# Reopening the logits accumulators between groups: ScalarE refill of PSUM replaces the conditional TensorE matmuls

A Trainium2 kernel in raw Bass, reviewed for correctness before it was run.

## The reference

~~~python
import numpy as np
import jax
import jax.numpy as jnp
def _softmax(x, axis=-1):
    return jax.nn.softmax(x, axis=axis)
def _gelu(x):
    return jax.nn.gelu(x, approximate=True)
def _silu(x):
    return jax.nn.silu(x)
def _sigmoid(x):
    return jax.nn.sigmoid(x)
def _layernorm(x, axis=-1, eps=1e-05):
    m = jnp.mean(x, axis=axis, keepdims=True)
    v = jnp.var(x, axis=axis, keepdims=True)
    return (x - m) / jnp.sqrt(v + eps)
def _scatter_add(tgt, idx, src, axis=0):
    return tgt.at[idx].add(src)
def _segment_sum(src, seg, n):
    return jax.ops.segment_sum(src, seg, n)
kernel_name = 'mk_rec_standalone_d1_rec_r8_b4fa67'
def setup_inputs(seed: int=0):
    np.random.seed(seed)
    _w = jnp.asarray
    def _rec_inputs():
        import jax
        import jax.numpy as jnp
        _rk = jax.random.key(seed)
        r_x = -9.29491e-05 + 1.00016 * jax.random.normal(jax.random.fold_in(_rk, 1), (2048, 39, 64), jnp.float32)
        return r_x
    r_x = _rec_inputs()
    def _L0_rec_setup():
        import jax, jax.numpy as jnp
        import numpy as np
        key = jax.random.key(seed)
        ks = jax.random.split(key, 4)
        B, F, D, A = (256, 39, 64, 64)
        x = jax.random.normal(ks[0], (B, F, D), dtype=jnp.float32)
        W_w = jax.random.normal(ks[1], (D, A), dtype=jnp.float32) * (1.0 / np.sqrt(D))
        b_w = jnp.zeros((A,), dtype=jnp.float32)
        W_h = jax.random.normal(ks[2], (A,), dtype=jnp.float32) * (1.0 / np.sqrt(A))
        b_h = jnp.zeros((1,), dtype=jnp.float32)
        W_p = jax.random.normal(ks[3], (D, 1), dtype=jnp.float32) * (1.0 / np.sqrt(D))
        b_p = jnp.zeros((1,), dtype=jnp.float32)
        return {'x': x, 'W_w': W_w, 'b_w': b_w, 'W_h': W_h, 'b_h': b_h, 'W_p': W_p, 'b_p': b_p}
    _L0_rec_all = _L0_rec_setup()
    _L0_rec_in = {k: v for k, v in _L0_rec_all.items() if k in ('W_w', 'b_w', 'W_h', 'b_h', 'W_p', 'b_p')}
    del _L0_rec_all
    return {'r_x': r_x, 'L0_rec_W_w': _L0_rec_in['W_w'], 'L0_rec_b_w': _L0_rec_in['b_w'], 'L0_rec_W_h': _L0_rec_in['W_h'], 'L0_rec_b_h': _L0_rec_in['b_h'], 'L0_rec_W_p': _L0_rec_in['W_p'], 'L0_rec_b_p': _L0_rec_in['b_p']}
def reference(r_x, L0_rec_W_w, L0_rec_b_w, L0_rec_W_h, L0_rec_b_h, L0_rec_W_p, L0_rec_b_p):
    import jax
    import jax.numpy as jnp
    def _L0_rec_ref(x, W_w, b_w, W_h, b_h, W_p, b_p):
        import jax, jax.numpy as jnp
        import numpy as np
        B, F, D = x.shape
        row, col = np.triu_indices(F, k=1)
        ip = x[:, row, :] * x[:, col, :]
        hidden = jax.nn.relu(jnp.einsum('bpd,da->bpa', ip, W_w) + b_w)
        logits = jnp.einsum('bpa,a->bp', hidden, W_h) + b_h[0]
        a = jax.nn.softmax(logits, axis=1)[:, :, None]
        pooled = jnp.sum(a * ip, axis=1)
        return pooled @ W_p + b_p
    y = _L0_rec_ref(r_x, L0_rec_W_w, L0_rec_b_w, L0_rec_W_h, L0_rec_b_h, L0_rec_W_p, L0_rec_b_p)
    return y
_drawn_inputs = setup_inputs
def setup_inputs(seed=0):
    import zlib
    import numpy as np
    out = dict(_drawn_inputs(seed))
    spreads = {'L0_rec_b_w': (0.0, 0.1)}
    factors = {}
    for name, (base, spread) in spreads.items():
        noise = np.random.default_rng([zlib.crc32(name.encode()), seed]).standard_normal(out[name].shape)
        drawn = base * np.exp(spread * noise) if base else spread * noise
        out[name] = jnp.asarray(drawn.astype(out[name].dtype))
    for name, factor in factors.items():
        out[name] = (out[name] * factor).astype(out[name].dtype)
    return out
~~~

## The kernel before

This version passed the check below.

~~~python
import concourse.bass as bass
from concourse import mybir
from contextlib import ExitStack
def bass_pairwise_attention_pooling(
    nc: bass.Bass,
    x: bass.AP,
    w_hidden: bass.AP,
    b_hidden: bass.AP,
    w_logit: bass.AP,
    b_logit: bass.AP,
    w_out: bass.AP,
    b_out: bass.AP,
    y: bass.AP,
):
    fp32 = mybir.dt.float32
    ALU = mybir.AluOpType
    ACT = mybir.ActivationFunctionType
    AX = mybir.AxisListType
    BATCHES, FIELDS, D = x.shape
    A = w_hidden.shape[1]
    P = 2 * D
    assert P == 128 and A == D and FIELDS % 2 == 1
    HALF = BATCHES // 2
    OFFSETS = FIELDS // 2
    PAIRS = FIELDS * OFFSETS
    WIDE = FIELDS + OFFSETS
    QUADS = 4
    STEPS = HALF // QUADS
    GROUP_STEPS = P // 2 // QUADS
    GROUPS = STEPS // GROUP_STEPS
    BLOCK_STEPS = 4
    BLOCKS = STEPS // BLOCK_STEPS
    GROUP_BLOCKS = GROUP_STEPS // BLOCK_STEPS
    ROW_DUOS = BLOCK_STEPS * QUADS // 2
    BLOCK_DUOS = 2 * ROW_DUOS
    ROWS = D + FIELDS
    TILE = 32
    LINE = 2 * TILE
    assert D == 2 * TILE and FIELDS >= TILE and WIDE <= LINE
    FIRST_FIELD = FIELDS - TILE
    PIECES = ((FIRST_FIELD, TILE), (0, FIRST_FIELD))
    assert GROUP_BLOCKS == 4
    BANK = 512
    HCOLS = (PAIRS + 1) // 2
    THIRDS = 3
    CHUNKS = THIRDS * BLOCK_STEPS
    ITEMS = CHUNKS + 1
    CROSS_AT = 2
    CHUNK = 2 * PAIRS // THIRDS
    XCOLS = ROW_DUOS * FIELDS
    LOWEST = -3.0e38
    assert XCOLS <= BANK and CHUNK <= BANK and CHUNK * THIRDS == 2 * PAIRS
    SLOTS = (1, 0, 1, 0, 2, 0, 1, 2, 0, 1, 0, 2)
    GRAM_SLOT = 2
    HELD = 7
    def place(item):
        return CROSS_AT if item == "gram" else item + (item >= CROSS_AT)
    def slot_of(item):
        return GRAM_SLOT if item == "gram" else SLOTS[item]
    def reads_before(item, v):
        others = [place(other) for other in (*range(CHUNKS), "gram") if slot_of(other) == slot_of(item)]
        same = [at for at in others if at < place(item)]
        if same:
            return ITEMS * v + max(same) + 1
        if isinstance(v, int) and v == 0:
            return None
        return ITEMS * (v - 1) + max(others) + 1
    FIRST_X = ((0, slice(0, ROW_DUOS), 2), (0, slice(ROW_DUOS, 2 * ROW_DUOS), 0), (1, slice(0, 2 * ROW_DUOS), 2))
    first_x_dram = x.rearrange("(v u b) f d -> u f v b d", v=BLOCKS, u=2)
    x_rows_dram = x.rearrange("(v p h) f (e d) -> h e f v p d", v=BLOCKS, h=2, e=2)
    gram = nc.dram_tensor("gram", [BATCHES, FIELDS, WIDE], fp32, kind="Internal").ap()
    gram_blocks = gram.rearrange("(v u p h) i w -> h u i v p w", h=2, v=BLOCKS, u=2)
    gram_rows = gram.rearrange("(t q h) i w -> h q t (i w)", h=2, q=QUADS)
    y_rows_dram = y.rearrange("(g c) o -> g (c o)", g=GROUPS)
    ctx = ExitStack()
    with ctx:
        def sb(name, shape, dt=fp32):
            return ctx.enter_context(nc.sbuf_tensor(name, shape, dt))
        def ps(name, shape):
            return ctx.enter_context(nc.psum_tensor(name, shape, fp32))
        def sem(name):
            return ctx.enter_context(nc.semaphore(name))
        w_tiles = sb("w_tiles", [P, P])
        b_col = sb("b_col", [P, 1])
        wp_col = sb("wp_col", [P, 1])
        bh_col = sb("bh_col", [P, 1])
        bp_col = sb("bp_col", [P, 1])
        head_cols = sb("head_cols", [P, 2, TILE + GROUP_STEPS - 1])
        head_w = sb("head_w", [P, BLOCK_STEPS, 2, TILE])
        ident = sb("ident", [P, P])
        first_x_rows = sb("first_x_rows", [ROWS, 2 * ROW_DUOS, D])
        x_rows = sb("x_rows", [P, BLOCK_DUOS, 2, TILE])
        x_wide = sb("x_wide", [P, BLOCK_DUOS, LINE])
        x_scaled = sb("x_scaled", [P, BLOCK_DUOS, FIELDS])
        prod = sb("prod", [P, BLOCK_STEPS, QUADS * PAIRS])
        hidden = sb("hidden", [P, BLOCK_STEPS, 2, 2 * PAIRS])
        gram_out = sb("gram_out", [P, 2, 2, ROW_DUOS, WIDE])
        values = sb("values", [P, 2 * HCOLS])
        neg_max = sb("neg_max", [P, 1])
        exp_bias = sb("exp_bias", [P, 1])
        logits_copy = sb("logits_copy", [P, 2, HCOLS])
        exps = sb("exps", [P, 2, HCOLS])
        weighted = sb("weighted", [P, 2 * HCOLS])
        exp_sum = sb("exp_sum", [P, 1])
        pooled = sb("pooled", [P, 1])
        inv_sum = sb("inv_sum", [P, 1])
        y_all = sb("y_all", [P, GROUPS])
        y_rows = sb("y_rows", [GROUPS, P])
        z = ps("z", [P, 3, 2, BANK])
        logits = ps("logits", [P, 2, BANK])
        zeroed = sem("zeroed")
        x_rows_zeroed = sem("x_rows_zeroed")
        z_cleared = sem("z_cleared")
        w_loaded = sem("w_loaded")
        head_cols_loaded = sem("head_cols_loaded")
        b_col_loaded = sem("b_col_loaded")
        wp_col_loaded = sem("wp_col_loaded")
        scalars_loaded = sem("scalars_loaded")
        head_w_ready = sem("head_w_ready")
        ident_ready = sem("ident_ready")
        first_x_loaded = [sem(f"first_x_loaded{i}") for i in range(3)]
        x_loaded = sem("x_loaded")
        x_cols_ready = sem("x_cols_ready")
        x_turned = sem("x_turned")
        x_spread = sem("x_spread")
        act_spread = sem("act_spread")
        x_scaled_ready = sem("x_scaled_ready")
        gram_wrapped = sem("gram_wrapped")
        gram_written = [sem(f"gram_written{i}") for i in range(2)]
        values_loaded = sem("values_loaded")
        first_prod_ready = sem("first_prod_ready")
        prod_ready = sem("prod_ready")
        z_claimed = sem("z_claimed")
        z_ready = sem("z_ready")
        z_read = sem("z_read")
        half_done = sem("half_done")
        logits_done = sem("logits_done")
        logits_opened = sem("logits_opened")
        max_ready = sem("max_ready")
        bias_ready = sem("bias_ready")
        logits_free = sem("logits_free")
        exps_ready = sem("exps_ready")
        pooled_ready = sem("pooled_ready")
        inv_ready = sem("inv_ready")
        y_ready = sem("y_ready")
        y_turned = sem("y_turned")
        y_rows_ready = sem("y_rows_ready")
        y_stored = sem("y_stored")
        N_SCALARS = 2
        GRAM_DMAS = 4
        VALUE_DMAS = 2 * QUADS
        block = ctx.enter_context(nc.Block())
        @block.sync
        def _(sp):
            def load(v):
                if isinstance(v, int) and v == 1:
                    sp.wait_ge(x_rows_zeroed, 1)
                else:
                    sp.wait_ge(x_spread, v + 1)
                for h in range(2):
                    for e in range(2):
                        for j, (first, rows) in enumerate(PIECES):
                            at = h * D + e * TILE
                            sp.dma_start(x_rows[at:at + rows, :, j, :],
                                         x_rows_dram[h, e, first:first + rows, bass.ds(v, 1), :, :]
                                         ).then_inc(x_loaded, 16)
            def write_gram(v, slot):
                sp.wait_ge(gram_wrapped, v + 1)
                for u in range(2):
                    for h in range(2):
                        at = (h ^ u) * D
                        sp.dma_start(gram_blocks[h, u, :, bass.ds(v, 1), :, :],
                                     gram_out[at:at + FIELDS, slot, u, :, :]).then_inc(gram_written[slot], 16)
            def load_values(g):
                if not (isinstance(g, int) and g == 0):
                    sp.wait_ge(pooled_ready, g)
                for written in gram_written:
                    sp.wait_ge(written, 16 * GRAM_DMAS * (GROUP_BLOCKS // 2) * (g + 1))
                for q in range(QUADS):
                    for h in range(2):
                        at = 32 * q + GROUP_STEPS * h
                        first = gram_rows[h, q, bass.ds(GROUP_STEPS * g, GROUP_STEPS), 1:2]
                        bands = bass.AP(first.tensor, first.offset,
                                        [first.ap[0], [WIDE + 1, FIELDS], [1, OFFSETS]])
                        sp.dma_start(values[at:at + GROUP_STEPS, 0:PAIRS].rearrange(
                            "p (i k) -> p i k", k=OFFSETS), bands).then_inc(values_loaded, 16)
            for i, (u, batches, _) in enumerate(FIRST_X):
                sp.dma_start(first_x_rows[u * D:u * D + FIELDS, batches, :],
                             first_x_dram[u, :, 0, batches, :]).then_inc(first_x_loaded[i], 16)
            for h in range(2):
                sp.dma_start(b_col[h * D:(h + 1) * D, :],
                             b_hidden.rearrange("(a o) -> a o", o=1)).then_inc(b_col_loaded, 16)
            for h in range(2):
                sp.dma_start(wp_col[h * D:(h + 1) * D, :], w_out).then_inc(wp_col_loaded, 16)
            sp.wait_ge(zeroed, 1)
            for h in range(2):
                for b in range(2):
                    at = GROUP_STEPS - 1 + GROUP_STEPS * (h ^ b)
                    sp.dma_start(head_cols[h * D:(h + 1) * D, b, at:at + 1],
                                 w_logit.rearrange("(a o) -> a o", o=1)).then_inc(head_cols_loaded, 16)
            for col, scalar in ((bh_col, b_logit), (bp_col, b_out)):
                sp.dma_start(col[:, :],
                             scalar.rearrange("(a o) -> a o", o=1).broadcast_to((P, 1))).then_inc(scalars_loaded, 16)
            load(1)
            def group(g, last=False):
                for m in range(GROUP_BLOCKS):
                    v = GROUP_BLOCKS * g + m
                    write_gram(v, m % 2)
                    if not (last and m >= GROUP_BLOCKS - 2):
                        load(v + 2)
                load_values(g)
            group(0)
            with sp.Fori(1, GROUPS - 1) as g:
                group(g)
            group(GROUPS - 1, last=True)
            sp.wait_ge(y_rows_ready, 1)
            sp.dma_start(y_rows_dram, y_rows[:, :]).then_inc(y_stored, 16)
            sp.wait_ge(y_stored, 16)
        @block.gpsimd
        def _(pool):
            nc.gpsimd.memset(ident[:, :], 0.0).then_inc(ident_ready, 1)
            pool.wait_ge(ident_ready, 1)
            nc.gpsimd.affine_select(out=ident[:, :], in_=ident[:, :], compare_op=ALU.not_equal, fill=1.0, base=0,
                                    pattern=[[-1, P]], channel_multiplier=1).then_inc(ident_ready, 1)
            def place_heads(step):
                pool.wait_ge(logits_done, step - BLOCK_STEPS + 1)
                at = GROUP_STEPS - 1 - step % GROUP_STEPS
                nc.gpsimd.tensor_copy(head_w[:, step % BLOCK_STEPS, :, :],
                                      head_cols[:, :, at:at + TILE]).then_inc(head_w_ready, 1)
            def wrap_gram(v):
                pool.wait_ge(z_read, ITEMS * v + place("gram") + 1)
                rows = gram_out[0:ROWS, v % 2, :, :, :].rearrange("p u d w -> p (u d) w")
                nc.gpsimd.tensor_copy(rows[:, :, FIELDS:WIDE], rows[:, :, 0:OFFSETS]).then_inc(gram_wrapped, 1)
            pool.wait_ge(head_cols_loaded, 16 * 4)
            for step in range(BLOCK_STEPS):
                at = GROUP_STEPS - 1 - step
                nc.gpsimd.tensor_copy(head_w[:, step, :, :], head_cols[:, :, at:at + TILE]).then_inc(head_w_ready, 1)
            wrap_gram(0)
            for step in range(BLOCK_STEPS, STEPS):
                if step % BLOCK_STEPS == BLOCK_STEPS - 1:
                    wrap_gram(step // BLOCK_STEPS)
                place_heads(step)
        @block.vector
        def _(dve):
            nc.vector.memset(head_cols[:, :, :], 0.0).then_inc(zeroed, 1)
            nc.vector.memset(z[TILE:D, GRAM_SLOT, 0, QUADS * FIELDS:XCOLS], 0.0).then_inc(z_cleared, 1)
            nc.vector.memset(x_rows[:, :, 1, :], 0.0).then_inc(x_rows_zeroed, 1)
            nc.vector.memset(values[:, PAIRS:2 * HCOLS], 0.0)
            nc.vector.memset(logits[:, 1, PAIRS - HCOLS:HCOLS], LOWEST).then_inc(logits_free, 1)
            def spread(v):
                dve.wait_ge(x_loaded, 16 * 4 * len(PIECES) * v)
                dve.wait_ge(prod_ready, BLOCK_STEPS * v)
                dve.wait_ge(z_ready, ITEMS * (v - 1) + place("gram") + 1)
                nc.vector.transpose(x_wide[:, :, :].rearrange("p q f -> p (q f)"),
                                    x_rows[:, :, :, :].rearrange("p q j d -> p (q j d)")).then_inc(x_turned, 1)
                dve.wait_ge(x_turned, v)
                nc.vector.tensor_copy(x_wide[:, :, FIELDS:WIDE], x_wide[:, :, 0:OFFSETS]).then_inc(x_spread, 1)
                nc.vector.tensor_scalar(x_scaled[:, :, :], x_wide[:, :, 0:FIELDS], wp_col[:, 0:1], None,
                                        ALU.mult).then_inc(x_scaled_ready, 1)
            def spread_first():
                dve.wait_ge(x_cols_ready, 1)
                cols = z[:, FIRST_X[0][2], 0, 0:QUADS * FIELDS].rearrange("p (q f) -> p q f", f=FIELDS)
                nc.vector.tensor_copy(x_wide[:, 0:QUADS, 0:FIELDS], cols).then_inc(x_spread, 1)
                nc.vector.tensor_copy(x_wide[:, 0:QUADS, FIELDS:WIDE], cols[:, :, 0:OFFSETS]).then_inc(x_spread, 1)
            def multiply(v, i, duos=slice(0, QUADS), ready=prod_ready):
                first, stride, count = QUADS * i + duos.start, duos.step or 1, len(range(QUADS)[duos])
                x0 = x_wide[:, first:first + 1, 0:FIELDS]
                one = bass.AP(x0.tensor, x0.offset, [x0.ap[0], [stride * LINE, count], [1, FIELDS], [0, OFFSETS]])
                x1 = x_wide[:, first:first + 1, 1:1 + FIELDS]
                other = bass.AP(x1.tensor, x1.offset, [x1.ap[0], [stride * LINE, count], [1, FIELDS], [1, OFFSETS]])
                p0 = prod[:, i, PAIRS * duos.start:PAIRS * duos.start + 1]
                out = bass.AP(p0.tensor, p0.offset, [p0.ap[0], [stride * PAIRS, count], [OFFSETS, FIELDS], [1, OFFSETS]])
                if i == 0:
                    dve.wait_ge(x_spread, v + 2)
                if not (isinstance(v, int) and v == 0):
                    dve.wait_ge(z_ready, ITEMS * (v - 1) + place(THIRDS * i + THIRDS - 1) + 1)
                elif i in (1, 2):
                    dve.wait_ge(act_spread, 2 * i)
                nc.vector.tensor_tensor(out, one, other, ALU.mult).then_inc(ready, 1)
            def find_max(g):
                if isinstance(g, int) and g == GROUPS - 1:
                    dve.wait_ge(logits_done, GROUP_STEPS * (g + 1))
                    found = logits[:, :, 0:HCOLS]
                else:
                    dve.wait_ge(logits_free, g + 2)
                    found = logits_copy[:, :, :]
                nc.vector.tensor_reduce(neg_max[:, :], found, AX.XY, ALU.max, negate=True).then_inc(max_ready, 1)
                dve.wait_ge(max_ready, g + 1)
                nc.vector.tensor_scalar(exp_bias[:, :], neg_max[:, :], bh_col[:, 0:1], bh_col[:, 0:1],
                                        ALU.subtract, ALU.add).then_inc(bias_ready, 1)
            def pool_group(g):
                dve.wait_ge(exps_ready, g + 1)
                dve.wait_ge(values_loaded, 16 * VALUE_DMAS * (g + 1))
                nc.vector.tensor_tensor_reduce(out=weighted[:, :], in0=exps[:, :, :].rearrange("p b n -> p (b n)"),
                                               in1=values[:, :], scale=1.0, scalar=0.0,
                                               op0=ALU.mult, op1=ALU.add, accum_out=pooled[:, :]).then_inc(pooled_ready, 1)
                nc.vector.reciprocal(inv_sum[:, :], exp_sum[:, :]).then_inc(inv_ready, 1)
                dve.wait_ge(pooled_ready, g + 1)
                dve.wait_ge(inv_ready, g + 1)
                nc.vector.tensor_scalar(y_all[:, bass.ds(g, 1)], pooled[:, :], inv_sum[:, 0:1], bp_col[:, 0:1],
                                        ALU.mult, ALU.add).then_inc(y_ready, 1)
            def block_work(v, to_max=None, to_pool=None, more=True):
                multiply(v, 0)
                if to_max is not None:
                    find_max(to_max)
                multiply(v, 1)
                multiply(v, 2)
                if to_pool is not None:
                    pool_group(to_pool)
                multiply(v, 3)
                if more:
                    spread(v + 1)
            def group(g):
                block_work(GROUP_BLOCKS * g + 1, to_max=g - 1)
                block_work(GROUP_BLOCKS * g + 2, to_pool=g - 1)
                block_work(GROUP_BLOCKS * g + 3)
                block_work(GROUP_BLOCKS * g + 4)
            spread_first()
            multiply(0, 0, slice(0, QUADS, 2), first_prod_ready)
            multiply(0, 0, slice(1, QUADS, 2))
            for i in range(1, BLOCK_STEPS):
                multiply(0, i)
            dve.wait_ge(wp_col_loaded, 16 * 2)
            spread(1)
            dve.wait_ge(scalars_loaded, 16 * N_SCALARS)
            for v in range(1, GROUP_BLOCKS + 1):
                block_work(v)
            with dve.Fori(1, GROUPS - 1) as g:
                group(g)
            block_work(BLOCKS - 3, to_max=GROUPS - 2)
            block_work(BLOCKS - 2, to_pool=GROUPS - 2)
            block_work(BLOCKS - 1, more=False)
            find_max(GROUPS - 1)
            pool_group(GROUPS - 1)
            dve.wait_ge(y_turned, 1)
            nc.vector.tensor_copy(y_rows[:, :].rearrange("g (t e) -> g t e", t=GROUP_STEPS),
                                  z[0:GROUPS, 0, 0, 0:P].rearrange("g (e t) -> g t e", t=GROUP_STEPS)
                                  ).then_inc(y_rows_ready, 1)
        @block.scalar
        def _(act):
            def spread_rest():
                for i, (u, batches, slot) in enumerate(FIRST_X[1:]):
                    first, end = batches.start // 2, batches.stop // 2
                    act.wait_ge(x_cols_ready, i + 2)
                    cols = z[:, slot, u, first * FIELDS:end * FIELDS].rearrange("p (q f) -> p q f", f=FIELDS)
                    wide = x_wide[:, ROW_DUOS * u + first:ROW_DUOS * u + end, :]
                    nc.scalar.copy(wide[:, :, 0:FIELDS], cols).then_inc(act_spread, 1)
                    nc.scalar.copy(wide[:, :, FIELDS:WIDE], cols[:, :, 0:OFFSETS]).then_inc(act_spread, 1)
            def rectify(v, j):
                i, k = j // THIRDS, j % THIRDS
                if k == 0 and not (isinstance(v, int) and v == 0):
                    act.wait_ge(logits_done, BLOCK_STEPS * (v - 1) + i + 1)
                act.wait_ge(z_ready, ITEMS * v + place(j) + 1)
                nc.scalar.activation(hidden[:, i, :, CHUNK * k:CHUNK * (k + 1)], z[:, slot_of(j), :, 0:CHUNK],
                                     ACT.Relu, bias=b_col[:, 0:1]).then_inc(z_read, 1)
            def copy_gram(v, slot, writes):
                act.wait_ge(z_ready, ITEMS * v + place("gram") + 1)
                if not (isinstance(writes, int) and writes == 0):
                    act.wait_ge(gram_written[slot], 16 * GRAM_DMAS * writes)
                nc.scalar.copy(gram_out[0:ROWS, slot, :, :, 0:FIELDS],
                               z[0:ROWS, GRAM_SLOT, :, 0:XCOLS].rearrange("p u (d f) -> p u d f", f=FIELDS)
                               ).then_inc(z_read, 1)
            def copy_logits(g):
                act.wait_ge(logits_opened, g + 2)
                if not (isinstance(g, int) and g == 0):
                    act.wait_ge(exps_ready, g)
                nc.scalar.copy(logits_copy[:, :, :], logits[:, :, 0:HCOLS]).then_inc(logits_free, 1)
            def exponentials(g, taken):
                act.wait_ge(bias_ready, g + 1)
                if not (isinstance(g, int) and g == 0):
                    act.wait_ge(pooled_ready, g)
                    act.wait_ge(inv_ready, g)
                nc.scalar.activation(exps[:, :, :], taken, ACT.Exp, bias=exp_bias[:, 0:1],
                                     accum_out=exp_sum[:, :]).then_inc(exps_ready, 1)
            def block_work(v, slot, writes, to_copy=None, to_exp=None):
                for j in range(CHUNKS):
                    rectify(v, j)
                    if j == CROSS_AT - 1:
                        copy_gram(v, slot, writes)
                    if j == 4 and to_copy is not None:
                        copy_logits(to_copy)
                    if j == 9 and to_exp is not None:
                        exponentials(to_exp, logits_copy[:, :, :])
            for h in range(2):
                for c in range(2):
                    act.dma_start(w_tiles[h * D:(h + 1) * D, c * A:(c + 1) * A], w_hidden).then_inc(w_loaded, 16)
            spread_rest()
            act.wait_ge(x_spread, 2)
            act.wait_ge(act_spread, 4)
            act.wait_ge(wp_col_loaded, 16 * 2)
            nc.scalar.mul(x_scaled[:, :, :], x_wide[:, :, 0:FIELDS], wp_col[:, 0:1]).then_inc(x_scaled_ready, 1)
            act.wait_ge(b_col_loaded, 16 * 2)
            block_work(0, 0, 0)
            block_work(1, 1, 0)
            block_work(2, 0, 1)
            block_work(3, 1, 1)
            with act.Fori(1, GROUPS - 1) as g:
                for m in range(GROUP_BLOCKS):
                    block_work(GROUP_BLOCKS * g + m, m % 2, GROUP_BLOCKS // 2 * g + m // 2,
                               to_copy=g - 1 if m == 0 else None, to_exp=g - 1 if m == 1 else None)
            for m in range(GROUP_BLOCKS):
                v = BLOCKS - GROUP_BLOCKS + m
                block_work(v, m % 2, v // 2, to_copy=GROUPS - 2 if m == 0 else None,
                           to_exp=GROUPS - 2 if m == 1 else None)
            exponentials(GROUPS - 1, logits[:, :, 0:HCOLS])
        @block.tensor
        def _(pe):
            def transpose(slot, u, duos):
                rows = slice(u * D, u * D + FIELDS)
                for d in duos:
                    duo = first_x_rows[rows, 2 * d:2 * d + 2, :].rearrange("f h d -> f (h d)")
                    last = nc.tensor.matmul(z[:, slot, u, FIELDS * d:FIELDS * (d + 1)], duo, ident[rows, rows],
                                            is_transpose=True, start=True, stop=True, tile_position=(u * D, 0))
                last.then_inc(x_cols_ready, 1)
            def gram_matrices(v):
                for d in range(ROW_DUOS):
                    for u in range(2):
                        for h in range(2):
                            row, col, duo = h * D, (h ^ u) * D, u * ROW_DUOS + d
                            last = nc.tensor.matmul(z[col:col + FIELDS, GRAM_SLOT, u, FIELDS * d:FIELDS * (d + 1)],
                                                    x_scaled[row:row + D, duo, :], x_wide[row:row + D, duo, 0:FIELDS],
                                                    start=True, stop=True, tile_position=(row, col))
                last.then_inc(z_ready, 1)
            def chunk(v, j):
                i, k = j // THIRDS, j % THIRDS
                for a in range(0, A, TILE):
                    for b in range(2):
                        for h in range(2):
                            row, col, first = h * D, (h ^ b) * A + a, 2 * PAIRS * b + CHUNK * k
                            last = nc.tensor.matmul(z[col:col + TILE, slot_of(j), b, 0:CHUNK],
                                                    w_tiles[row:row + D, col:col + TILE],
                                                    prod[row:row + D, i, first:first + CHUNK],
                                                    start=True, stop=True, tile_position=(row, col))
                last.then_inc(z_ready, 1)
            def hidden_layer(v, j):
                i, k = j // THIRDS, j % THIRDS
                if isinstance(v, int) and v == 0 and i == 0:
                    pe.wait_ge(first_prod_ready if k == 0 else prod_ready, 1)
                elif k == 0:
                    pe.wait_ge(prod_ready, BLOCK_STEPS * v + i + 1)
                before = reads_before(j, v)
                if before is not None:
                    pe.wait_ge(z_read, before)
                elif j == 1:
                    pe.wait_ge(act_spread, 2)
                nc.tensor.sem_inc(z_claimed, 1)
                chunk(v, j)
            def cross_work(v):
                j = CROSS_AT
                pe.wait_ge(x_scaled_ready, v + 1)
                if j % THIRDS == 0:
                    pe.wait_ge(prod_ready, BLOCK_STEPS * v + j // THIRDS + 1)
                if isinstance(v, int) and v == 0:
                    pe.wait_ge(x_spread, 2)
                    pe.wait_ge(act_spread, 4)
                else:
                    pe.wait_ge(z_read, reads_before("gram", v))
                pe.wait_ge(z_read, reads_before(j, v))
                nc.tensor.sem_inc(z_claimed, 1)
                gram_matrices(v)
                chunk(v, j)
            def open_logits():
                for b in range(2):
                    for q in range(QUADS):
                        last = nc.tensor.matmul(logits[TILE * q:TILE * (q + 1), b, HCOLS + 1:HCOLS + 3],
                                                w_tiles[b * D:(b + 1) * D, 0:TILE], w_tiles[b * D:(b + 1) * D, 0:2],
                                                start=True, stop=True, skip_group_check=True,
                                                tile_position=(b * D, TILE * q))
                last.then_inc(logits_opened, 1)
            def logit_half(e, half):
                for q in range(QUADS):
                    for c in range(2):
                        part, row, b = half ^ c, c * A, q // 2
                        first, cols = q % 2 * PAIRS + part * HCOLS, HCOLS - part
                        last = nc.tensor.matmul(logits[TILE * q:TILE * (q + 1), part, 0:cols],
                                                head_w[row:row + A, e, b, :],
                                                hidden[row:row + A, e, b, first:first + cols],
                                                start=False, stop=True, skip_group_check=True,
                                                tile_position=(row, TILE * q))
                return last
            def first_half(v, i):
                pe.wait_ge(head_w_ready, BLOCK_STEPS * v + i + 1)
                pe.wait_ge(z_read, ITEMS * v + place(THIRDS * i + THIRDS - 1) + 1)
                nc.tensor.sem_inc(z_claimed, 1)
                logit_half(i, i % 2).then_inc(half_done, 1)
            def second_half(v, i):
                pe.wait_ge(half_done, BLOCK_STEPS * v + i + 1)
                nc.tensor.sem_inc(z_claimed, 1)
                logit_half(i, 1 - i % 2).then_inc(logits_done, 1)
            def block_work(v, following=True):
                def chunks(*js):
                    for j in js:
                        if j >= HELD:
                            hidden_layer(v, j)
                        elif following:
                            hidden_layer(v + 1, j)
                chunks(7)
                pe.wait_ge(logits_free, v // GROUP_BLOCKS + 1)
                first_half(v, 0)
                chunks(8)
                second_half(v, 0)
                chunks(9)
                first_half(v, 1)
                chunks(10, 11)
                second_half(v, 1)
                chunks(0)
                first_half(v, 2)
                chunks(1)
                second_half(v, 2)
                if following:
                    cross_work(v + 1)
                chunks(3)
                first_half(v, 3)
                chunks(4)
                second_half(v, 3)
                if following:
                    with pe.If(v % GROUP_BLOCKS == GROUP_BLOCKS - 1):
                        open_logits()
                chunks(5, 6)
            pe.wait_ge(ident_ready, 2)
            pe.wait_ge(z_cleared, 1)
            for i, (u, batches, slot) in enumerate(FIRST_X):
                pe.wait_ge(first_x_loaded[i], 16)
                transpose(slot, u, range(batches.start // 2, batches.stop // 2))
            pe.wait_ge(w_loaded, 16 * 4)
            for j in range(CROSS_AT):
                hidden_layer(0, j)
            cross_work(0)
            pe.wait_ge(logits_free, 1)
            nc.tensor.sem_inc(z_claimed, 1)
            open_logits()
            for j in range(CROSS_AT + 1, HELD):
                hidden_layer(0, j)
            with pe.Fori(0, BLOCKS - 1) as v:
                block_work(v)
            block_work(BLOCKS - 1, following=False)
            pe.wait_ge(y_ready, GROUPS)
            nc.tensor.matmul(z[0:GROUPS, 0, 0, 0:P], y_all[:, :], ident[:, :],
                             is_transpose=True, start=True, stop=True).then_inc(y_turned, 1)
_INS = ['r_x', 'L0_rec_W_w', 'L0_rec_b_w', 'L0_rec_W_h', 'L0_rec_b_h', 'L0_rec_W_p', 'L0_rec_b_p']
_OUTS = [((2048, 1), 'float32')]
def kernel(**inputs):
    import numpy as _np
    import concourse.bacc as _bacc
    from concourse import mybir as _mybir
    from concourse.bass_utils import run_bass_kernel_spmd as _run
    nc = _bacc.Bacc("TRN2", target_bir_lowering=False, num_devices=1)
    arrays, args = {}, []
    for name in _INS:
        a = _np.ascontiguousarray(inputs[name])
        arrays[f"in_{name}_dram"] = a
        args.append(nc.dram_tensor(f"in_{name}_dram", a.shape, _mybir.dt.from_np(a.dtype), kind="ExternalInput").ap())
    for i, (shape, dtype) in enumerate(_OUTS):
        dt = _mybir.dt.from_np(_np.dtype(dtype))
        args.append(nc.dram_tensor(f"out_{i}_dram", shape, dt, kind="ExternalOutput").ap())
    bass_pairwise_attention_pooling(nc, *args)
    r = _run(nc, [arrays], core_ids=[0])
    return r.results[0]["out_0_dram"]
~~~

## The change

The logits of sixteen steps accumulate in two PSUM banks, which must be emptied for the next group. Formerly TensorE did this inside its block loop, with a conditional set of start matmuls that cleared the written bits. Now ScalarE copies the finished logits to SBUF and then copies a constant `blank` tile over them (zeros, with the padding column at `LOWEST`), so the next group's `start=False` matmuls add onto zero. The `If` leaves the TensorE loop, `open_logits` runs once at the start, and a new semaphore `logits_copied` tells VectorE that the copy can be read.

~~~diff
--- before.py
+++ after.py
@@ -98,8 +98,9 @@
         values = sb("values", [P, 2 * HCOLS])
         neg_max = sb("neg_max", [P, 1])
         exp_bias = sb("exp_bias", [P, 1])
         logits_copy = sb("logits_copy", [P, 2, HCOLS])
+        blank = sb("blank", [P, 2, HCOLS])
         exps = sb("exps", [P, 2, HCOLS])
         weighted = sb("weighted", [P, 2 * HCOLS])
         exp_sum = sb("exp_sum", [P, 1])
         pooled = sb("pooled", [P, 1])
@@ -134,9 +135,10 @@
         z_ready = sem("z_ready")
         z_read = sem("z_read")
         half_done = sem("half_done")
         logits_done = sem("logits_done")
-        logits_opened = sem("logits_opened")
+        logits_copied = sem("logits_copied")
+        blank_ready = sem("blank_ready")
         max_ready = sem("max_ready")
         bias_ready = sem("bias_ready")
         logits_free = sem("logits_free")
         exps_ready = sem("exps_ready")
@@ -246,8 +248,11 @@
             nc.vector.memset(z[TILE:D, GRAM_SLOT, 0, QUADS * FIELDS:XCOLS], 0.0).then_inc(z_cleared, 1)
             nc.vector.memset(x_rows[:, :, 1, :], 0.0).then_inc(x_rows_zeroed, 1)
             nc.vector.memset(values[:, PAIRS:2 * HCOLS], 0.0)
             nc.vector.memset(logits[:, 1, PAIRS - HCOLS:HCOLS], LOWEST).then_inc(logits_free, 1)
+            nc.vector.memset(blank[:, 0, :], 0.0)
+            nc.vector.memset(blank[:, 1, 0:PAIRS - HCOLS], 0.0)
+            nc.vector.memset(blank[:, 1, PAIRS - HCOLS:HCOLS], LOWEST).then_inc(blank_ready, 1)
             def spread(v):
                 dve.wait_ge(x_loaded, 16 * 4 * len(PIECES) * v)
                 dve.wait_ge(prod_ready, BLOCK_STEPS * v)
                 dve.wait_ge(z_ready, ITEMS * (v - 1) + place("gram") + 1)
@@ -281,9 +286,9 @@
                 if isinstance(g, int) and g == GROUPS - 1:
                     dve.wait_ge(logits_done, GROUP_STEPS * (g + 1))
                     found = logits[:, :, 0:HCOLS]
                 else:
-                    dve.wait_ge(logits_free, g + 2)
+                    dve.wait_ge(logits_copied, g + 1)
                     found = logits_copy[:, :, :]
                 nc.vector.tensor_reduce(neg_max[:, :], found, AX.XY, ALU.max, negate=True).then_inc(max_ready, 1)
                 dve.wait_ge(max_ready, g + 1)
                 nc.vector.tensor_scalar(exp_bias[:, :], neg_max[:, :], bh_col[:, 0:1], bh_col[:, 0:1],
@@ -360,12 +365,13 @@
                 nc.scalar.copy(gram_out[0:ROWS, slot, :, :, 0:FIELDS],
                                z[0:ROWS, GRAM_SLOT, :, 0:XCOLS].rearrange("p u (d f) -> p u d f", f=FIELDS)
                                ).then_inc(z_read, 1)
             def copy_logits(g):
-                act.wait_ge(logits_opened, g + 2)
+                act.wait_ge(logits_done, GROUP_STEPS * (g + 1))
                 if not (isinstance(g, int) and g == 0):
                     act.wait_ge(exps_ready, g)
-                nc.scalar.copy(logits_copy[:, :, :], logits[:, :, 0:HCOLS]).then_inc(logits_free, 1)
+                nc.scalar.copy(logits_copy[:, :, :], logits[:, :, 0:HCOLS]).then_inc(logits_copied, 1)
+                nc.scalar.copy(logits[:, :, 0:HCOLS], blank[:, :, :]).then_inc(logits_free, 1)
             def exponentials(g, taken):
                 act.wait_ge(bias_ready, g + 1)
                 if not (isinstance(g, int) and g == 0):
                     act.wait_ge(pooled_ready, g)
@@ -389,8 +395,9 @@
             act.wait_ge(act_spread, 4)
             act.wait_ge(wp_col_loaded, 16 * 2)
             nc.scalar.mul(x_scaled[:, :, :], x_wide[:, :, 0:FIELDS], wp_col[:, 0:1]).then_inc(x_scaled_ready, 1)
             act.wait_ge(b_col_loaded, 16 * 2)
+            act.wait_ge(blank_ready, 1)
             block_work(0, 0, 0)
             block_work(1, 1, 0)
             block_work(2, 0, 1)
             block_work(3, 1, 1)
@@ -461,13 +468,12 @@
                 chunk(v, j)
             def open_logits():
                 for b in range(2):
                     for q in range(QUADS):
-                        last = nc.tensor.matmul(logits[TILE * q:TILE * (q + 1), b, HCOLS + 1:HCOLS + 3],
-                                                w_tiles[b * D:(b + 1) * D, 0:TILE], w_tiles[b * D:(b + 1) * D, 0:2],
-                                                start=True, stop=True, skip_group_check=True,
-                                                tile_position=(b * D, TILE * q))
-                last.then_inc(logits_opened, 1)
+                        nc.tensor.matmul(logits[TILE * q:TILE * (q + 1), b, HCOLS + 1:HCOLS + 3],
+                                         w_tiles[b * D:(b + 1) * D, 0:TILE], w_tiles[b * D:(b + 1) * D, 0:2],
+                                         start=True, stop=True, skip_group_check=True,
+                                         tile_position=(b * D, TILE * q))
             def logit_half(e, half):
                 for q in range(QUADS):
                     for c in range(2):
                         part, row, b = half ^ c, c * A, q // 2
@@ -512,11 +518,8 @@
                 chunks(3)
                 first_half(v, 3)
                 chunks(4)
                 second_half(v, 3)
-                if following:
-                    with pe.If(v % GROUP_BLOCKS == GROUP_BLOCKS - 1):
-                        open_logits()
                 chunks(5, 6)
             pe.wait_ge(ident_ready, 2)
             pe.wait_ge(z_cleared, 1)
             for i, (u, batches, slot) in enumerate(FIRST_X):
~~~

## The check

The check is the build for the chip, then a run in the instruction-level simulator with its race detector on. The run must end, and the outputs must be finite and agree with the reference within bounds. The ways it can end:

A. it passes
B. a data race: two accesses to the same memory (SBUF, PSUM or DRAM) that nothing orders, a PSUM bank conflict among them
C. a semaphore race: a wait that different increments can meet, or an increment or clear that is not ordered with a wait and can change what the wait sees
D. deadlock or hang: instructions wait on each other for ever, whether the build finds the cycle, the simulator stops, or the run times out
E. NaN or inf turns up in an output or on the way
F. wrong values: finite, but they differ from the reference by more than the check allows
G. a read of memory that was never written or still holds another tile's data, or an access out of bounds
H. the build refuses the kernel: no space, an operand or instruction that the hardware rules do not allow, or a check of the builder such as low-precision accumulation
I. the chip stops the program with an error

## The review, before the run

Sizes: PAIRS = 741, HCOLS = 371, GROUP_STEPS = 16, GROUPS = 16, BLOCKS = 64. Bank 0 uses columns 0..370. Bank 1 takes matmul output in 0..369 and holds padding in column 370.

**Accumulation without a start matmul.** `open_logits` clears the bits of both banks in all four quadrants once, so step 0 of group 0 overwrites and sets the bits of its columns. ScalarE writes do not change the bits (the Trainium skill, "PSUM — Partial Sum Buffer"), so later groups add onto what ScalarE left. That is 0.0 in every matmul column. Zero is the one seed that is right with the bit set or clear. No matmul touches bank 1 column 370, because `cols = HCOLS - part` stops at 370. `blank[:, 1, PAIRS - HCOLS:HCOLS]` writes `LOWEST` back there. `skip_group_check=True` stays on the logit matmuls.

**TensorE against ScalarE on `logits`.** `copy_logits(g)` waits for `logits_done >= 16(g+1)`. Each `second_half` increments once, four per block, so this is the end of group g. `second_half` follows its `first_half` through `half_done`. TensorE next writes logits in block 4(g+1), after `pe.wait_ge(logits_free, v // GROUP_BLOCKS + 1)`, which is g+2: one memset plus g+1 refills. The increment now sits on the refill, so both the copy and the refill precede the next matmul.

**`logits_copied`.** Copies 0..14 give 15 increments. `find_max(g)` waits for g+1, at most 15. The last group reads PSUM directly after `logits_done >= 256`. `logits_copy` is overwritten only after `exps_ready >= g`, and that exponential waited for VectorE's `bias_ready`.

**`logits_free`.** VectorE makes the first increment. ScalarE's first depends on `logits_done`, which depends on TensorE having waited for that first one. No wait can be met by a different increment.

**`blank`.** Three memsets cover [0, 0:371], [1, 0:370] and [1, 370]. Only the last increments `blank_ready`. VectorE finishes in order, and the counted waits on `prod_ready` already rely on this. ScalarE waits before its first block.

**Deadlock.** In ScalarE's block v = 4(g+1), the copy comes after `rectify(v, 4)`. TensorE issues `chunks(4)`, then `second_half(v-1, 3)`, which needs only `half_done`. So the wait needs no later ScalarE work. TensorE can then run chunks 5, 6 and 7 of block v and stop at `logits_free`. Chunk 7 needs the read of item 4, which precedes the copy. There is no cycle.

**First opening.** `open_logits` loses its increment, but TensorE runs it before `first_half(0, 0)`. Each bank uses the same row tile in both (bank b, row b·64). ScalarE sees it finished through `logits_done`.

**Rules and space.** ScalarE may write fp32 to PSUM. Output [128, 2, 371] has the same two-bank pattern as the existing read. `blank` adds 2968 bytes per partition to about 132 KB. The semaphore count grows by one.

**Least trusted place.** These adjacent ScalarE instructions have no wait between them:
`nc.scalar.copy(logits_copy[:, :, :], logits[:, :, 0:HCOLS])`
`nc.scalar.copy(logits[:, :, 0:HCOLS], blank[:, :, :])`
This is a write after a read on one engine. ScalarE's queue is strict FIFO, and its stream reads each element before a later instruction's stream writes it. The known same-engine danger is a read after a write, which this is not. However, `spread` waits on VectorE's own `prod_ready` before overwriting `x_wide`, and `copy_logits` waits on ScalarE's own `exps_ready`. A detector that demands a semaphore here too would report this pair. `act.wait_ge(logits_copied, g + 1)` between them would close it for certain. No line in the earlier version settles the point, since its other same-engine overwrites have waits somewhere between.

Numerics are unchanged: adding to zero replaces an overwrite.

A 0.62, B 0.29, C 0.02, D 0.01, E 0.01, F 0.02, G 0.01, H 0.02, I 0.00

Forecast: A

## The result

The version failed with a data race.

~~~text
RaceCondition: Single-core race (core 0)
WRITE(logits) without proper synchronization with prior op READ(logits) which is Activation instruction #68, but this WRITE is only synchronized with Activation instructions through #64.
Prior Instruction I-1677 : ACT TensorCopy wait:S[exps_ready]>=R[Activation_tmp_1674] out=[dt.float32@logits_copy_set:[[742, 128], [1, 742]]] in=[dt.float32@logits_set:[[1024, 128], [512, 2], [1, 371]]]  update:S[logits_copied]++1
Current Instruction I-1678 : ACT TensorCopy out=[dt.float32@logits_set:[[1024, 128], [512, 2], [1, 371]]] in=[dt.float32@blank_set:[[742, 128], [1, 742]]]  update:S[logits_free]++1
~~~

## The repair

A later version passed the same check. Against the failing version:

~~~diff
--- before.py
+++ after.py
@@ -370,6 +370,7 @@
                 if not (isinstance(g, int) and g == 0):
                     act.wait_ge(exps_ready, g)
                 nc.scalar.copy(logits_copy[:, :, :], logits[:, :, 0:HCOLS]).then_inc(logits_copied, 1)
+                act.wait_ge(logits_copied, g + 1)
                 nc.scalar.copy(logits[:, :, 0:HCOLS], blank[:, :, :]).then_inc(logits_free, 1)
             def exponentials(g, taken):
                 act.wait_ge(bias_ready, g + 1)
~~~

## Why

**The fault.** `copy_logits` issues two ScalarE instructions that touch the same bytes of `logits`, with no wait between them:

`nc.scalar.copy(logits_copy[:, :, :], logits[:, :, 0:HCOLS]).then_inc(logits_copied, 1)`
`nc.scalar.copy(logits[:, :, 0:HCOLS], blank[:, :, :]).then_inc(logits_free, 1)`

The first reads `logits` and the second overwrites it. The tool names exactly these two: I-1677 reads `logits` and increments `logits_copied`, and I-1678 writes `logits` and increments `logits_free`. The new increment of `logits_copied` is waited on only by VectorE in `find_max`. ScalarE never waits on it, so nothing the detector counts puts the end of the read before the write. Being adjacent in one engine's queue does not count.

**The numbers.** The message puts the read at Activation instruction #68 and says the write is synchronized only through #64. The code gives the same distance.

- Before the refill, ScalarE has waited for `logits_done` at 16(g+1).
- For the first group, that increment comes from `second_half(3, 3)` on TensorE, which follows `chunks(4)`, that is `hidden_layer(4, 4)`.
- That chunk uses slot 2. It waits for `z_read` at 13·4 + 2 + 1 = 55, which is `copy_gram` of block 4.
- After `copy_gram`, ScalarE issues `rectify` for j = 2, 3 and 4, and then the copy of the logits. The copy is therefore four instructions past the last one known to be finished.

The absolute numbers also agree if the four `w_tiles` loads are counted. Four loads, four spread copies, one `mul` and 55 `z_read` producers make 64. Three more `rectify` calls and the copy make 68. That places the report in the first trip of ScalarE's loop, where `to_copy` is 0. The tool's numbering rule is not printed, so this match is a reconstruction.

The old version had no ScalarE write to these columns. TensorE reused them, and it did so after `logits_free`, which the copy itself incremented. That wait is still there, but the reset on ScalarE is now the first overwrite after the read, and only bare program order stands between the two.

**The repair.** One line is added between the two copies: `act.wait_ge(logits_copied, g + 1)`. Copy g makes increment g+1, and no other instruction increments `logits_copied`. The wait is therefore met only when this copy has completed. It cannot hang, because its producer is the instruction just before it on the same engine. It supplies a real completion order between read and write, so it is a cure and does not merely hide the report. The repaired version passed the whole check.

**What has nothing to do with it.** The rest of the change stands unaltered in the passing version: the single `open_logits`, accumulation onto zeros, the `LOWEST` padding column, the three `blank` memsets under one `blank_ready`, and the new wait in `find_max`.

**Not settled.** No run shows whether the unordered pair would ever have given wrong logits.

## On a chip

Nothing shown settles whether a chip would be harmed. The Trainium skill's page "ScalarE: Activation LUTs" says that back-to-back ACTIVATEs overlap by about 93 ns, and the VectorE page measures stale data for a read after a write on one engine. Neither page measures one instruction's write against an earlier instruction's read on the same engine. ScalarE's queue is strict FIFO, so the pair may be harmless there, but that is not shown.

## The review in hindsight

The review found the exact pair, described the hazard, and even wrote the line that the repair adds. It still chose A, with 0.62 against 0.29 for B.

The step that went wrong is: "ScalarE's queue is strict FIFO, and its stream reads each element before a later instruction's stream writes it." That argues about the hardware, while the check runs a race detector, so it could not close the suspicion. It also assumed without support that issue order fixes the order of the two streams.

The review then set aside its best evidence: "No line in the earlier version settles the point, since its other same-engine overwrites have waits somewhere between." That observation should have pushed toward B. `spread` waits on VectorE's own `prod_ready` before it overwrites `x_wide`, `find_max` waits on `max_ready`, and `second_half` waits on TensorE's own `half_done`. In a passing kernel that waits on its own engine this often, a read and an overwrite of the same bytes with no wait between them stand out.

Following `logits_done` back through `reads_before(4, v)` would have shown that ScalarE's known progress stops at `copy_gram`, four instructions before the read.

The other conclusions, on counts, zero-seeded accumulation and deadlock, agree with the passing repaired version.

## What to carry to other kernels

When a change moves the reset of a buffer onto the engine that reads it, check that a wait or an explicit drain before the overwrite proves the read complete, for example a wait on the read's own completion increment. A wait that another engine performs on that increment does not hold back the overwrite unless the overwriting engine in turn waits on that engine, and the race detector did not accept adjacency in one queue. Follow the engine's latest waits back to find the last of its own instructions they prove complete; an access after that point to the bytes about to be overwritten is not yet proved complete.
